# A change to a kernel

A Trainium2 kernel in raw Bass. Each change is traced through the code before it is run; then its result is given, and at the end why.

## The inputs

From the reference program:

~~~python
kernel_name = 'mk_adaln_attn_ffn_d2_seqx_r4_ca2e54'
~~~

The reference program's inputs, by name, type and shape:

~~~text
x: float32 [16, 256, 256]
fside_BxSxS_0: float32 [16, 256, 256]
itok_B_0_5: int32 [16]
itok_B_0_63: int32 [16]
condB_zX: float32 [16]
condB_zY: float32 [16]
condB_zR: float32 [16]
itok_B_0_15: int32 [16]
L0_cond_braak_embed: float32 [6, 256]
L0_attn_w_qkv: float32 [768, 256]
L0_attn_b_qkv: float32 [768]
L0_attn_w_out: float32 [256, 256]
L0_attn_b_out: float32 [256]
L0_cond2_W: float32 [64, 256, 256]
L0_cond2_b: float32 [64, 256]
L0_ffn_w_gate: float32 [704, 256]
L0_ffn_w_up: float32 [704, 256]
L0_ffn_w_down: float32 [256, 704]
L1_attn_g_norm: float32 [256]
L1_attn_W_qkv: float32 [256, 3072]
L1_attn_W_out: float32 [1024, 256]
L1_attn_pm: float32 [2, 16, 16, 64]
L1_cond2_fc1_w: float32 [1024, 256]
L1_cond2_fc1_b: float32 [1024]
L1_cond2_fc2_w: float32 [192, 1024]
L1_cond2_fc2_b: float32 [192]
L1_cond2_experts_w: float32 [16, 64, 1024]
L1_cond2_experts_b: float32 [16, 64]
L1_ffn_w_router: float32 [8, 256]
L1_ffn_W1: float32 [8, 1024, 256]
L1_ffn_b1: float32 [8, 1024]
L1_ffn_W2: float32 [8, 256, 1024]
L1_ffn_b2: float32 [8, 256]
L1_ffn_Ws1: float32 [1024, 256]
L1_ffn_bs1: float32 [1024]
L1_ffn_Ws2: float32 [256, 1024]
L1_ffn_bs2: float32 [256]
~~~

## The kernel

This version passes the check below. Parts that the changes do not touch are left out, as marked.

~~~python
from contextlib import ExitStack
import numpy as np
import concourse.bass as bass
from concourse import mybir
F32 = mybir.dt.float32
BF16 = mybir.dt.bfloat16
F32R = mybir.dt.float32r
U32 = mybir.dt.uint32
I32 = mybir.dt.int32
ALU = mybir.AluOpType
ACT = mybir.ActivationFunctionType
AX = mybir.AxisListType
B = 16
TOK = 4096
FFN = 704
# ... lines 16 to 20 left out
EPS = float(np.finfo(np.float32).eps)
class Steps:
    def __init__(self, sem):
        self.sem, self.n = sem, 0
    def up(self):
        self.n += 1
        return self.sem, 1
# ... lines 28 to 39 left out
        inst = e.matmul(out, l, r, start=k == 0, stop=k == len(pairs) - 1)
# ... lines 41 to 45 left out
def program(nc, a, out):
    ctx = ExitStack()
    with ctx:
        def sem(name):
            return ctx.enter_context(nc.semaphore(name))
        stage = []
        def tile(name, *shape, dt=F32):
            n = int(np.prod(shape))
            return folded(stage[0].enter_context(nc.sbuf_tensor(name, [128, n], dt))[:, :], shape)
# ... lines 55 to 65 left out
        banks = [ctx.enter_context(nc.psum_tensor(f"bank{i}", [128, 512], F32)) for i in range(8)]
# ... lines 67 to 80 left out
        s_const, l_ids = sem("s_const"), sem("l_ids")
        l_x = [sem(f"l_x{i}") for i in range(2)]
        s_v, s_a, s_p = sem("vector_step"), sem("scalar_step"), sem("gpsimd_step")
        vs, ac, po = Steps(s_v), Steps(s_a), Steps(s_p)
# ... lines 85 to 127 left out
        xn, ex = [xe[:, 0:FFN], xe[:, FFN:2 * FFN]], [xe[:, 2 * FFN:3 * FFN], xe[:, 3 * FFN:4 * FFN]]
# ... lines 129 to 132 left out
        l_wa, l_in, l_wc, l_bc, l_rw = sem("l_wa"), sem("l_in"), sem("l_wcat"), sem("l_bcat"), sem("l_rot")
        l_R = [sem(f"l_R{i}") for i in range(2)]
        l_wb = [sem(f"l_wb{i}") for i in range(2)]
        p_S, p_T, p_PV = sem("p_scores"), sem("p_turned"), sem("p_values")
        p_rsT, p_bc, p_wo, p_s0, p_p0, p_pv0, p_qk, p_v = (sem(f"p_{n}") for n in (
            "rsT", "bc", "wo0", "s0", "p0", "pv0", "qk0", "v0"))
        p_cat, p_txq, p_gu, p_th, p_dn, p_wt = (sem(f"p_{n}") for n in ("cat", "txq", "gu", "th", "dn", "wt"))
        v_mx, v_ri, v_on, v_xa, v_m0, v_n0, v_xlo, v_rq, v_V = (sem(f"v_{n}") for n in (
            "max", "ri", "on0", "xattn", "m0", "n0", "xlo", "rotread", "V0"))
        v_c2, v_st, v_xqlo, v_g, v_mul, v_hlo, v_xf, v_wlo = (sem(f"v_{n}") for n in (
            "c2", "steps", "xqlo", "gated", "mul", "hlo", "xffn", "wlo"))
        c_P, c_PT, c_rsT, c_bc, c_e0, c_pt0, c_x1, c_xq, c_th, c_h, c_wh = (sem(f"c_{n}") for n in (
            "P", "PT", "rsT", "bc", "e0", "pt0", "x1", "xq", "tanh", "hhi", "whi"))
        g_V, g_tq, g_rot, g_q = sem("g_V"), sem("g_tq"), sem("g_rot"), sem("g_quant")
# ... lines 147 to 369 left out
            def up(b, st, c):
                if not 0 <= b < B:
                    return
                k4 = 4 * b + 2 * st
                if c:
                    e.wait_ge(v_g, k4 + 1)
                elif st:
                    e.wait_ge(v_mul, k4)
                elif b + 3 < B:
                    e.wait_ge(c_e0, b + 4)
                else:
                    e.wait_ge(v_V, B)
                i = ((7, 5), (5, 6))[st][c]
                matmuls3(e, banks[i][:, 0:352], [
                    (cut(xqT, lambda x: x[:, k, st * 128:st * 128 + 128]),
                     cut(wuT, lambda x: x[:, k, c * 352:c * 352 + 352])) for k in range(2)]).then_inc(p_gu, 1)
# ... lines 386 to 471 left out
        def act_ab(e):
            def exps(P):
                if not 0 <= P < 8 * B:
                    return
                b, p = divmod(P, 8)
                mx, rs = mx0[b % 2], rs0[b % 2]
                if p == 0 and b >= 2:
                    e.wait_ge(p_rsT, b - 1)
                for g in range(2):
                    n = 2 * p + g
                    bank, dst = banks[2 * (P % 2) + g], Ph[P % 2][g]
                    e.wait_ge(v_mx, 2 * P + g + 1)
                    if P >= 2:
                        e.wait_ge(p_T, 2 * (P - 2) + g + 1)
                    e.activation(dst[:, 0, :], bank[:, 0:128], ACT.Exp, bias=mx[:, 0, n:n + 1], scale=1.0,
                                 accum_out=rs[:, 0, n:n + 1])
                    e.activation(dst[:, 1:3, :], bank[:, 128:384].rearrange("p (a n) -> p a n", a=2), ACT.Exp,
                                 bias=mx[:, 1, n:n + 1], scale=1.0, accum_out=rs[:, 1, n:n + 1]).then_inc(c_P, 1)
# ... lines 490 to 577 left out
            for b in range(-2, B + 2):
                for p in range(8):
# ... lines 580 to 582 left out
                    exps(P + 1)
# ... lines 584 to 603 left out
        def dve_ab(e):
# ... lines 605 to 622 left out
            def normal_out(b):
# ... lines 624 to 627 left out
                e.tensor_tensor(OT0, halves(4), OT0, ALU.mult).then_inc(v_on, 1)
            def add_attention(b):
# ... lines 630 to 632 left out
                for d in range(2):
                    inst = e.scalar_tensor_tensor(out=X[:, b, d, :], in0=halves(7)[:, d, :], scalar=b_out0[:, d:d + 1],
                                                  in1=X[:, b, d, :], op0=ALU.add, op1=ALU.add)
# ... lines 636 to 641 left out
            def first_norm(b):
# ... lines 643 to 649 left out
                e.tensor_scalar(P0[:, 0, :], P0[:, 0, :], st0[:, 4:5], None, ALU.mult)
                e.tensor_scalar(P0[:, 1, :], P0[:, 1, :], st0[:, 5:6], None, ALU.mult).then_inc(v_n0, 1)
# ... lines 652 to 656 left out
            def rotate(b, qk):
# ... lines 658 to 663 left out
                for eo in range(2):
                    inst = e.scalar_tensor_tensor(out=rt0[qk][:, eo, :, :], in0=pqk[:, eo:eo + 1, :].broadcast_to((128, 2, 256)),
                                                  scalar=b_qk0[:, 2 * qk + eo:2 * qk + eo + 1], in1=rot0[:, eo:eo + 2, :],
                                                  op0=ALU.add, op1=ALU.mult)
                inst.then_inc(v_rq, 1)
            def add_v(b):
# ... lines 670 to 676 left out
                for sub in range(2):
                    pv, bv = (x.rearrange("p (g s c d) -> p g s c d", g=4, s=2, c=4)[:, :, sub] for x in (
                        banks[7][:, :], b_v0.rearrange("p s n -> p (s n)")))
                    inst = e.tensor_tensor(Vp[b % 2][:, :, 4 * sub:4 * sub + 4, 16 * sub:16 * sub + 16], pv, bv, ALU.add)
                inst.then_inc(v_V, 1)
            def add_category(b):
# ... lines 683 to 687 left out
                e.tensor_tensor(c2.rearrange("p (s n) -> p s n", s=2), halves(5), bv, ALU.add).then_inc(v_c2, 1)
            def scales(i, P, W, src):
# ... lines 690 to 696 left out
                e.tensor_scalar(m, m, 1.0 / 6.0, 1e-12, ALU.mult, ALU.max).then_inc(*vs.up())
# ... lines 698 to 700 left out
                e.tensor_scalar(rs, rs, 1.0 - 2.0 ** -23, None, ALU.mult).then_inc(*vs.up())
            def steps(i, P, W, src):
                nb = W // 16
                r3 = qr[i % 2][0:P, 0:nb].rearrange("p (n o) -> p n o", o=1).broadcast_to((P, nb, 16))
                x, s = xn[i % 2][0:P, 0:W], ex[i % 2][0:P, 0:W]
                e.wait_ge(s_v, vs.n)
                e.tensor_tensor(x.rearrange("p (n k) -> p n k", k=16), src.rearrange("p (n k) -> p n k", k=16), r3,
                                ALU.mult).then_inc(*vs.up())
# ... lines 709 to 711 left out
                e.tensor_scalar(s, s, 1.0, MAGIC, ALU.max, ALU.mult).then_inc(v_st, 1)
# ... lines 713 to 723 left out
            def gated(b, st, c):
# ... lines 725 to 727 left out
                e.scalar_tensor_tensor(out=sg[c], in0=sg[c], scalar=1.0, in1=banks[5 + st + c][:, 0:352],
                                       op0=ALU.add, op1=ALU.mult).then_inc(v_g, 1)
            def multiply(b, st, c):
# ... lines 731 to 736 left out
                e.scalar_tensor_tensor(out=hb[st][:, c * 352:c * 352 + 352], in0=sg[c], scalar=0.5,
                                       in1=banks[i][:, 0:352], op0=ALU.mult, op1=ALU.mult).then_inc(v_mul, 1)
# ... lines 739 to 758 left out
            def add_ffn(b):
# ... lines 760 to 762 left out
                e.tensor_tensor(X[:, b], halves(6), X[:, b], ALU.add).then_inc(v_xf, 1)
# ... lines 764 to 789 left out
            for cols, scale in ((slice(0, 256), 0.25), (slice(256, 768), 1.0)):
                inst = e.scalar_tensor_tensor(out=w_qkv0[1][:, :, cols], in0=raw0[:, :, cols], scalar=scale,
                                              in1=w_qkv0[0][:, :, cols].bitcast(F32), op0=ALU.mult, op1=ALU.subtract)
            inst.then_inc(v_wlo, 1)
            e.tensor_scalar(b_qk0[:, 0:2], b_qk0[:, 0:2], 0.25, None, ALU.mult).then_inc(*vs.up())
# ... lines 795 to 843 left out
        def pool_ab(e):
            def first_query(b):
# ... lines 846 to 853 left out
                e.tensor_tensor(q0, X[:, b], bias, ALU.add).then_inc(g_tq, 1)
                e.wait_ge(g_tq, b + 1)
            def combine(b, qk):
# ... lines 857 to 863 left out
                e.wait_ge(s_p, po.n)
                e.tensor_tensor(QK0[:, 2 * qk + 1, :], rt[:, 0, 1, :], rt[:, 1, 1, :], ALU.add).then_inc(g_rot, 1)
                e.wait_ge(g_rot, 2 * b + qk + 1)
            def rounded(i, P, W):
                nb = W // 16
                x, s = xn[i % 2][0:P, 0:W], ex[i % 2][0:P, 0:W]
                m3 = qm[i % 2][0:P, 0:nb].rearrange("p (n o) -> p n o", o=1).broadcast_to((P, nb, 16))
                e.wait_ge(v_st, i + 1)
                e.tensor_tensor(x, x, s, ALU.add).then_inc(*po.up())
                e.wait_ge(s_p, po.n)
                e.tensor_tensor(x, x, s, ALU.subtract).then_inc(*po.up())
                e.wait_ge(s_p, po.n)
                f, k = divmod(i - NB, 3)
                if 0 < i <= NB:
                    e.wait_ge(p_wt, i)
                elif i > NB and k == 0:
                    e.wait_ge(p_th, 4 * f)
                elif i > NB and k == 1:
                    e.wait_ge(p_txq, f + 1)
                elif i > NB and k == 2:
                    e.wait_ge(p_th, 4 * f + 2)
                e.tensor_tensor(hq[0:P, 0:W].rearrange("p (n k) -> p n k", k=16),
                                x.rearrange("p (n k) -> p n k", k=16), m3, ALU.mult).then_inc(g_q, 1)
                e.wait_ge(g_q, i + 1)
            set_constants(e)
            e.wait_ge(s_const, 1)
            for i in range(2):
                e.memset(Vp[i], 0.0).then_inc(g_V, 1)
                e.wait_ge(g_V, i + 1)
            first_query(0)
            for n in range(8):
                rounded(n, *blocks[n][0].shape)
            for b in range(-1, B + 2):
                for p in range(8):
                    n = 8 * (b + 2) + p
                    if b == -1 and n < NB:
                        rounded(n, *blocks[n][0].shape)
                    if p == 0 and 0 <= b - 2 < B:
                        rounded(quant_of(b - 2, 1), 128, FFN)
                    if p == 1:
                        combine(b + 1, 0)
                        if 0 <= b - 2 < B:
                            rounded(quant_of(b - 2, 2), 128, FFN)
                    if p == 2:
                        combine(b + 1, 1)
                    if p == 3:
                        first_query(b + 2)
                    if p == 4 and 0 <= b - 1 < B:
                        rounded(quant_of(b - 1, 0), 128, 512)
        next_stage()
        w1, wo1, lap = pair("w1", 2, 3072), tile("wo1", 8, 256), tile("lap", 2, 256)
        gn, zs, pmv, eps1 = tile("gn", 2), tile("zs", 4, 16), tile("pmv", 8, 128), tile("eps1", 1)
        rot1 = tile("rot1", 3, 256)
        later = tile("later", 6144)
        raw1 = folded(later, (2, 3072))
        Q1 = [tile("Q1", 4, 2, 256), folded(later[:, 0:2048], (4, 2, 256))]
        V1 = [tile("V1", 2, 1024), folded(later[:, 2048:4096], (2, 1024))]
# ... lines 921 to 927 stand in the diff
        mx1, rs1 = [tile(f"mx1{i}", 4) for i in range(2)], [tile(f"rs1{i}", 4) for i in range(2)]
        l_c, l_co, l_pm = sem("l_c"), sem("l_co"), [sem(f"l_pm{i}") for i in range(2)]
# ... lines 930 to 937 stand in the diff
        proj_bank = (6, 7, 7, 6, 6, 7, 6, 7)
        def sync_c(e):
            e.wait_ge(v_xf, B)
            for dst, src in ((lap, "lap"), (gn, "gn")):
                e.dma_start(dst, a[src]).then_inc(l_c, 16)
            for i, src in enumerate(("zX", "zY", "zR")):
                e.dma_start(zs[:, i, :], a[src].broadcast_to((128, B))).then_inc(l_c, 16)
            for c in range(6):
                e.dma_start(raw1[:, :, 512 * c:512 * c + 512], a["w1"][:, :, 512 * c:512 * c + 512]).then_inc(l_w1[c // 2], 16)
            for dst, src in ((rot1, "rot1k"), (pmv[0:64], "pmv"), (wo1, "wo1")):
                e.dma_start(dst, a[src]).then_inc(l_co, 16)
            for i in range(2):
                e.dma_start(K1[i][:, :, 0:16], a["pmk"]).then_inc(l_pm[i], 16)
        def pe_c(e):
            def scores(t):
                if not 0 <= t < 8 * B:
                    return
                b, s = divmod(t, 8)
                j, par = s // 2, b % 2
                bank = [banks[2 * (t % 2) + g] for g in range(2)]
                if t >= 2:
                    e.wait_ge(c_PT1, 2 * t - 2)
                    e.wait_ge(v_PT1, t - 1)
                for g in range(2):
                    e.matmul(bank[g][:, 0:288].rearrange("p (o n) -> p o n", o=2), identb, mask(144), start=True, stop=False)
                if s == 0 and b < 2:
                    e.wait_ge(l_pm[b], 16)
                if s % 2 == 0:
                    e.wait_ge(g_r1, 8 * b + 2 * j + 2)
                for sg in range(2):
                    for eo in range(2):
                        for g in range(2):
                            at = 64 * (s % 2) + 32 * g
                            inst = e.matmul(bank[g][:, 144 * sg:144 * sg + 144],
                                            Q1[par][at:at + 32, j, eo, 128 * sg:128 * sg + 128],
                                            K1[par][at:at + 32, 4 * j + 2 * eo + sg, :], start=False, stop=sg == 1 and eo == 1)
                inst.then_inc(p_S1, 1)
            def turn_heads(t):
                if not 0 <= t < 8 * B:
                    return
                P = P1[t % 2]
                bank = [banks[2 * (t % 2) + g] for g in range(2)]
                e.wait_ge(g_n1, t + 1)
                outs = [(bank[0][:, 128 * sg:128 * sg + 128], P[:, 2 * sg, 16:144]) for sg in range(2)]
                outs.append((bank[0][0:64, 256:384], Pm1[t % 2]))
                turn(e, outs).then_inc(p_T1, 1)
                turn(e, [(bank[1][:, 128 * sg:128 * sg + 128], P[:, 2 * sg + 1, 16:144]) for sg in range(2)]
                     ).then_inc(p_T1, 1)
            def values(t):
                if not 0 <= t < 8 * B:
                    return
                b, s = divmod(t, 8)
                at = slice(128 * (s % 4), 128 * (s % 4) + 128)
                e.wait_ge(c_PT1, 2 * t + 2)
                e.wait_ge(v_PT1, t + 1)
                if s == 0:
                    e.wait_ge(c_V1, 4 * b + 4)
                if s % 4 == 0 and t:
                    e.wait_ge(c_O1, t // 4)
                    e.wait_ge(v_O1, t // 4)
                if t == 0:
                    e.wait_ge(l_co, 48)
                for sg in range(2):
                    e.matmul(banks[4 + sg][:, at], pmv[32 * sg:32 * sg + 32, s, :], PmT1[t % 2][32 * sg:32 * sg + 32, :],
                             start=True, stop=False)
                for sg in range(2):
                    for g in range(2):
                        h = 2 * s + g
                        inst = e.matmul(banks[4 + sg][64 * g:64 * g + 64, at], V1[b % 2][:, sg, 64 * h:64 * h + 64],
                                        PT1[t % 2][:, g, sg, :], start=False, stop=True)
                inst.then_inc(p_PV1, 1)
            def project(b, n):
                if not 0 <= b < B:
                    return
                j, qk = divmod(n, 2)
                if n == 0:
                    e.wait_ge(v_xrlo, b + 1)
                    if b:
                        e.wait_ge(c_V1, 4 * b - 1)
                elif n == 1:
                    if b:
                        e.wait_ge(c_V1, 4 * b)
                elif n == 2:
                    e.wait_ge(v_x1r, 8 * b + 2)
                elif n == 3:
                    if b + 1 < B:
                        e.wait_ge(v_t7, b + 2)
                    else:
# ... lines 1026 to 1032 stand in the diff
                    if b >= 2:
                        e.wait_ge(v_back, b - 1)
                    else:
                        e.wait_ge(v_x1r, 8 * b + 3)
                else:
                    e.wait_ge(v_x1r, 8 * b + n - 1)
                if b == 0:
                    e.wait_ge(v_w1, 2 * qk + 2)
                for eo in range(2):
                    c = qk * 1024 + eo * 512 + j * 128
                    inst = matmuls3(e, halves(proj_bank[n])[:, eo, :], [
                        (cut(w1, lambda x: x[:, k, c:c + 128]), cut(xr[b % 2], lambda x: x[:, k, :])) for k in range(2)])
                inst.then_inc(p_qk1, 1)
            def project_v(b, sg, c):
                if not 0 <= b < B:
                    return
                if b == 0:
                    e.wait_ge(v_w1, 6)
                if sg == 0:
                    e.wait_ge(v_x1r, 8 * b + 7 + c)
                else:
                    e.wait_ge(c_V1, 4 * b + c + 1)
                sl = slice(sg * 128, sg * 128 + 128)
                matmuls3(e, banks[6 + c][:, :], [
                    (cut(xr[b % 2], lambda x: x[:, k, sl]),
                     cut(w1, lambda x: x[:, k, 2048 + c * 512:2048 + c * 512 + 512])) for k in range(2)]
                ).then_inc(p_V1, 1)
            def back(b, d):
                if not 0 <= b < B:
                    return
                if d == 0:
                    e.wait_ge(c_O1, 2 * b + 2)
                    e.wait_ge(v_O1, 2 * b + 2)
                    if b + 2 < B:
                        e.wait_ge(v_x1r, 8 * (b + 2) + 3)
                    elif b:
                        e.wait_ge(v_back, b)
                matmuls(e, halves(7)[:, d, :], [(wo1[:, f, d * 128:d * 128 + 128], OT1[:, f, :])
                                                for f in range(8)]).then_inc(p_back, 1)
            def laplace(b):
                if not 0 <= b < B:
                    return
                if b == 0:
                    e.wait_ge(l_c, 80)
                    e.wait_ge(v_xf, B)
                else:
                    e.wait_ge(v_x1r, 8 * (b - 1) + 1)
                for w in range(2):
                    inst = matmuls(e, halves(6)[:, w, :], [(lap[:, k, w * 128:w * 128 + 128], X[:, b, k, :])
                                                           for k in range(2)])
                inst.then_inc(p_lap, 1)
            def squares(b):
                if not 0 <= b < B:
                    return
                e.wait_ge(c_sq, b + 1)
                if b:
                    e.wait_ge(v_x1r, 8 * (b - 1) + 4)
                matmuls(e, banks[6][:, 0:256], [(ones, fu[:, k, :]) for k in range(2)]).then_inc(p_one, 1)
            for b in range(-2, B + 1):
                for s in range(8):
                    t = 8 * b + s
                    scores(t + 1)
                    if s == 0:
                        project(b + 1, 0)
                    if s == 1:
                        laplace(b + 2)
# ... lines 1099 to 1105 stand in the diff
                        project(b + 1, 6)
                    if s == 6:
                        project_v(b + 1, 0, 0)
                    if s == 7:
                        project_v(b + 1, 1, 0)
                    turn_heads(t)
                    values(t - 1)
                    if s == 0:
                        project(b + 1, 1)
                    if s == 1:
                        project(b + 1, 2)
# ... lines 1117 to 1123 stand in the diff
                        project(b + 1, 7)
                    if s == 6:
                        project_v(b + 1, 0, 1)
                    if s == 7:
                        project_v(b + 1, 1, 1)
        def act_c(e):
            def exps(t):
                if not 0 <= t < 8 * B:
                    return
                if t >= 2:
                    e.wait_ge(p_T1, 2 * t - 2)
                for g in range(2):
                    bank = banks[2 * (t % 2) + g]
                    e.wait_ge(v_mx1, 2 * t + g + 1)
                    for sg in range(2):
                        n = 2 * sg + g
                        inst = e.activation(P1[t % 2][:, n, :], bank[:, 144 * sg:144 * sg + 144], ACT.Exp,
                                            bias=mx1[t % 2][:, 2 * g + sg:2 * g + sg + 1], scale=1.0,
                                            accum_out=rs1[t % 2][:, n:n + 1])
                inst.then_inc(c_P1, 1)
            def copy_turned(t):
                if not 0 <= t < 8 * B:
                    return
                bank = banks[2 * (t % 2)]
                e.wait_ge(p_T1, 2 * t + 1)
                if t >= 2:
                    e.wait_ge(p_PV1, t - 1)
                e.activation(PT1[t % 2][:, 0], bank[:, 0:256].rearrange("p (a n) -> p a n", a=2), ACT.Copy).then_inc(c_PT1, 1)
                e.activation(PmT1[t % 2][0:64], bank[0:64, 256:384], ACT.Copy).then_inc(c_PT1, 1)
            def out_copy(t):
                if not 0 <= t < 8 * B or t % 4 != 3:
                    return
                b, half = t // 8, t // 4 % 2
                e.wait_ge(p_PV1, t + 1)
                if b:
                    e.wait_ge(p_back, 2 * b)
                else:
                    e.wait_ge(v_w1, 6)
                e.activation(OT1[:, 4 * half:4 * half + 4, 0:128], quarters(4), ACT.Copy).then_inc(c_O1, 1)
            def values_copy(b, sg, c):
                if not 0 <= b < B:
                    return
                e.wait_ge(p_V1, 4 * b + 2 * sg + c + 1)
                if b >= 2:
                    e.wait_ge(p_PV1, 8 * (b - 1))
                e.activation(V1[b % 2][:, sg, 512 * c:512 * c + 512], banks[6 + c][:, :], ACT.Copy).then_inc(c_V1, 1)
            def square(b):
                if not 0 <= b < B:
                    return
                e.wait_ge(v_t7, b + 1)
                e.activation(fu, fa, ACT.Square).then_inc(c_sq, 1)
            def root(b):
                if not 0 <= b < B:
                    return
                e.wait_ge(p_one, b + 1)
                e.wait_ge(g_eps, 1)
                if b:
                    e.wait_ge(v_xn, b)
                e.activation(rt1, banks[6][:, 0:256], ACT.Ln, bias=eps1[:, 0:1], scale=1.0 / 256.0).then_inc(c_rt, 1)
                e.wait_ge(c_rt, 2 * b + 1)
                e.activation(rt1, rt1, ACT.Exp, scale=-0.5).then_inc(c_rt, 1)
            def x_high(b):
                if not 0 <= b < B:
                    return
                e.wait_ge(v_xn, b + 1)
                if b >= 2:
                    e.wait_ge(p_V1, 4 * (b - 1))
                e.activation(xr[b % 2][0], fa, ACT.Copy).then_inc(c_xr, 1)
            def split_weights(c):
                e.wait_ge(l_w1[c // 2], 32)
                e.activation(w1[0][:, :, 512 * c:512 * c + 512], raw1[:, :, 512 * c:512 * c + 512], ACT.Copy,
                             scale=0.125 if c < 2 else 1.0).then_inc(c_w1, 1)
# ... lines 1196 to 1204 stand in the diff
                        values_copy(b + 1, 0, 1)
                    copy_turned(t)
                    if s % 4 == 0:
                        out_copy(t - 1)
                    if s == 2:
                        square(b + 2)
                    if s == 5:
                        x_high(b + 2)
                    if s == 6:
                        values_copy(b + 1, 0, 0)
                    if s == 7:
                        values_copy(b + 1, 1, 0)
                    if b == -2 and s < 6:
                        split_weights(s)
        def dve_c(e):
            def maxima(t):
                if not 0 <= t < 8 * B:
                    return
                e.wait_ge(p_S1, t + 1)
                if t >= 2:
                    e.wait_ge(c_P1, t - 1)
                for g in range(2):
                    e.tensor_reduce(mx1[t % 2][:, 2 * g:2 * g + 2],
                                    banks[2 * (t % 2) + g][:, 0:288].rearrange("p (a n) -> p a n", a=2),
                                    AX.X, ALU.max, negate=True).then_inc(v_mx1, 1)
            def invert(t):
                if not 0 <= t < 8 * B:
                    return
                e.wait_ge(c_P1, t + 1)
                e.reciprocal(rs1[t % 2], rs1[t % 2]).then_inc(v_ri1, 1)
            def copy_turned(t):
                if not 0 <= t < 8 * B:
                    return
                e.wait_ge(p_T1, 2 * t + 2)
                if t >= 2:
                    e.wait_ge(p_PV1, t - 1)
                e.tensor_copy(PT1[t % 2][:, 1], banks[2 * (t % 2) + 1][:, 0:256].rearrange("p (a n) -> p a n", a=2)
                              ).then_inc(v_PT1, 1)
            def out_copy(t):
                if not 0 <= t < 8 * B or t % 4 != 3:
                    return
                b, half = t // 8, t // 4 % 2
                e.wait_ge(p_PV1, t + 1)
                if b:
                    e.wait_ge(p_back, 2 * b)
                else:
                    e.wait_ge(v_w1, 6)
                e.tensor_copy(OT1[:, 4 * half:4 * half + 4, 128:256], quarters(5)).then_inc(v_O1, 1)
            def rotate(b, n):
                if not 0 <= b < B:
                    return
                k, pp = 8 * b + n, halves(proj_bank[n])
                e.wait_ge(p_qk1, k + 1)
                if k == 0:
                    e.wait_ge(l_co, 48)
                if k >= 2:
                    e.wait_ge(g_r1, k - 1)
                e.tensor_tensor(ta1[n % 2], pp, rot1[:, 0:2, :], ALU.mult)
                e.tensor_tensor(tb1[n % 2], pp, rot1[:, 1:3, :], ALU.mult).then_inc(v_x1r, 1)
            def differences(b):
                if not 0 <= b < B:
                    return
                y, zR, zN = X[:, b], zs[:, 2, b:b + 1], zs[:, 3, b:b + 1]
                if b:
                    e.wait_ge(p_one, b)
                    e.wait_ge(v_xrlo, b)
                else:
                    e.wait_ge(s_v, vs.n)
                e.tensor_scalar(fa, y, zN, zR, ALU.mult, ALU.add).then_inc(*vs.up())
                e.tensor_tensor(fu[:, :, 1:255], y[:, :, 0:254], y[:, :, 2:256], ALU.add)
                e.tensor_scalar(fu[:, :, 0:1], y[:, :, 1:2], 2.0, None, ALU.mult)
                e.tensor_scalar(fu[:, :, 255:256], y[:, :, 254:255], 2.0, None, ALU.mult).then_inc(*vs.up())
            def field(b):
                if not 0 <= b < B:
                    return
                y, zX, zY = X[:, b], zs[:, 0, b:b + 1], zs[:, 1, b:b + 1]
                e.wait_ge(s_v, vs.n)
                e.tensor_tensor(fa, fa, y, ALU.mult).then_inc(*vs.up())
                e.scalar_tensor_tensor(out=fu, in0=y, scalar=-2.0, in1=fu, op0=ALU.mult, op1=ALU.add).then_inc(*vs.up())
                e.wait_ge(s_v, vs.n)
                e.scalar_tensor_tensor(out=fa, in0=fu, scalar=zY, in1=fa, op0=ALU.mult, op1=ALU.add).then_inc(*vs.up())
                e.wait_ge(s_v, vs.n)
                e.wait_ge(p_lap, b + 1)
                e.scalar_tensor_tensor(out=fa, in0=halves(6), scalar=zX, in1=fa, op0=ALU.mult, op1=ALU.add
                                       ).then_inc(v_t7, 1)
            def normalize(b):
# ... lines 1291 to 1299 stand in the diff
                if not 0 <= b < B:
                    return
                e.wait_ge(c_xr, b + 1)
                e.tensor_tensor(xr[b % 2][1], fa, xr[b % 2][0].bitcast(F32), ALU.subtract).then_inc(v_xrlo, 1)
            def add_back(b):
                if not 0 <= b < B:
                    return
                e.wait_ge(p_back, 2 * b + 2)
                e.tensor_tensor(X[:, b], halves(7), X[:, b], ALU.add).then_inc(v_back, 1)
            def split_weights(c):
                cols = slice(512 * c, 512 * c + 512)
                e.wait_ge(c_w1, c + 1)
                e.scalar_tensor_tensor(out=w1[1][:, :, cols], in0=raw1[:, :, cols], scalar=0.125 if c < 2 else 1.0,
                                       in1=w1[0][:, :, cols].bitcast(F32), op0=ALU.mult, op1=ALU.subtract
                                       ).then_inc(v_w1, 1)
            e.wait_ge(l_c, 80)
            e.tensor_scalar(zs[:, 3, :], zs[:, 2, :], -1.0, None, ALU.mult).then_inc(*vs.up())
            for b in range(-2, B + 1):
                for s in range(8):
                    t = 8 * b + s
                    invert(t)
                    if s == 1:
                        rotate(b + 1, 1)
# ... lines 1323 to 1328 stand in the diff
                    if s == 6:
                        rotate(b + 1, 7)
                    maxima(t + 1)
                    if s == 0:
                        rotate(b + 1, 0)
                    if s == 2:
                        rotate(b + 1, 3)
                    if s == 4:
                        rotate(b + 1, 4)
                    if s == 5:
                        rotate(b + 1, 6)
                    copy_turned(t)
                    if s % 4 == 0:
                        out_copy(t - 1)
                    if s == 0:
# ... lines 1344 to 1351 stand in the diff
                        split_weights(s)
        def pool_c(e):
            def normal(t):
                if not 0 <= t < 8 * B:
                    return
                P, r = P1[t % 2], rs1[t % 2].rearrange("p (n o) -> p n o", o=1)
                e.wait_ge(v_ri1, t + 1)
                e.tensor_tensor(P[:, :, 16:144], P[:, :, 16:144], r.broadcast_to((128, 4, 128)), ALU.mult).then_inc(*po.up())
                if t >= 2:
                    e.wait_ge(p_T1, 2 * t - 2)
                e.wait_ge(s_p, po.n)
                e.tensor_tensor(Pm1[t % 2].rearrange("p (n m) -> p n m", n=4), P[:, :, 0:16], r.broadcast_to((128, 4, 16)),
                                ALU.mult).then_inc(g_n1, 1)
                e.wait_ge(g_n1, t + 1)
            def combine(b, n):
                if not 0 <= b < B:
                    return
                j, qk = divmod(n, 2)
                k, ta, tb = 8 * b + n, ta1[n % 2], tb1[n % 2]
                e.wait_ge(v_x1r, k + 1)
                if b >= 2:
                    e.wait_ge(p_S1, 8 * (b - 1))
                elif b == 1:
                    e.wait_ge(v_w1, 6)
                if qk:
                    ta, tb = (x.rearrange("p m (g s) -> p m g s", g=2) for x in (ta, tb))
                    out = [K1[b % 2][:, 4 * j + 2 * eo:4 * j + 2 * eo + 2, 16:144] for eo in range(2)]
                else:
                    out = [Q1[b % 2][:, j, eo, :] for eo in range(2)]
                e.tensor_tensor(out[0], ta[:, 0], ta[:, 1], ALU.subtract).then_inc(*po.up())
                e.wait_ge(s_p, po.n)
                e.tensor_tensor(out[1], tb[:, 0], tb[:, 1], ALU.add).then_inc(g_r1, 1)
                e.wait_ge(g_r1, k + 1)
            e.wait_ge(v_xf, B)
            e.memset(eps1, EPS).then_inc(g_eps, 1)
            e.wait_ge(g_eps, 1)
            for b in range(-2, B + 1):
                for s in range(8):
                    t = 8 * b + s
                    normal(t)
                    if s == 0:
                        combine(b + 1, 0)
                    if s == 1:
                        combine(b + 1, 1)
                    if s == 2:
                        combine(b + 1, 2)
                        combine(b + 1, 3)
                    if s == 4:
                        combine(b + 1, 4)
                    if s == 5:
                        combine(b + 1, 5)
                        combine(b + 1, 6)
                    if s == 6:
                        combine(b + 1, 7)
        next_stage()
        stage.pop().close()
# ... lines 1408 to 1417 left out
        l_d, l_dw = sem("l_d"), [sem(f"l_dw{i}") for i in range(3)]
        l_f2c, l_e, l_y = sem("l_f2c"), [sem(f"l_e{i}") for i in range(2)], [sem(f"l_y{i}") for i in range(2)]
        p_upD, p_trD, p_dnD, p_tyD, p_rtD = (sem(f"p_{n}D") for n in ("up", "tr", "dn", "ty", "rt"))
        c_gD, c_f2, c_yr = (sem(f"c_{n}D") for n in ("g", "f2", "yr"))
        v_hD, v_xD, v_f2, v_RD, v_yD, v_lg = (sem(f"v_{n}D") for n in ("h", "x", "f2", "R", "y", "lg"))
        c_wD, v_wD, WD = c_w1, v_w1, 6
        fixed_d = ((f1, f1raw[0], 0), (f1, f1raw[1], 512), (f2a, f2araw, 0))
        def sync_d(e):
            e.wait_ge(v_back, B)
# ... lines 1427 to 1455 left out
            def up(b, n):
                if not 0 <= b < B:
                    return
                k = 4 * b + n
                e.wait_ge(v_xD, b + 1)
                if b == 0:
                    e.wait_ge(v_wD, WD + n // 2 + 1)
                if k >= 4:
                    e.wait_ge(c_gD, k - 3)
                for m in range(2):
                    f = 2 * n + m
                    inst = matmuls3(e, halves(n)[:, m, :], [
                        (cut(f1, lambda x: x[:, k_, f * 128:f * 128 + 128]), cut(xD[b % 2], lambda x: x[:, k_, :]))
                        for k_ in range(2)])
                inst.then_inc(p_upD, 1)
# ... lines 1471 to 1550 left out
        def dve_d(e):
# ... lines 1552 to 1575 left out
            def rows(b):
# ... lines 1577 to 1581 left out
                e.tensor_tensor(R[:, 2 * b:2 * b + 2, :], halves(6), sb, ALU.add).then_inc(v_RD, 1)
            def add_bias(b):
# ... lines 1584 to 1589 left out
                e.tensor_scalar(y[:, 0, :], py[:, 0, :], f2b[:, 0:1], None, ALU.add)
                e.tensor_scalar(y[0:64, 1, :], py[0:64, 1, :], f2b[0:64, 1:2], None, ALU.add)
                e.wait_ge(l_e[b % 2], 32 * (b // 2 + 1))
                e.tensor_scalar(y[64:128, 1, :], py[64:128, 1, :], eb[b % 2][64:128, cb:cb + 1], None, ALU.add
# ... lines 1594 to 1606 left out
            e.tensor_scalar(sb2, sb2, SCALE, None, ALU.mult).then_inc(*vs.up())
# ... lines 1608 to 1637 left out
        l_z, l_s, l_i = sem("l_z"), sem("l_s"), sem("l_i")
        l_ew1, l_ew2, l_er, l_ex, l_eb, l_o, l_cg = ([sem(f"l_{n}{i}") for i in range(k)] for n, k in (
            ("ew1", 2), ("ew2", 2), ("er", 2), ("ex", 2), ("eb", 2), ("o", 2), ("cg", 4)))
        l_out = sem("l_out")
        p_upE, p_trE, p_dnE, c_gE, v_hE, v_xT, v_oE = p_upD, p_trD, p_dnD, c_gD, v_hD, v_xD, v_RD
        c_w1E, v_w1E, c_w2E, v_w2E = c_w1, v_w1, sem("c_w2E"), sem("v_w2E")
        v_route, v_cb, p_rank, c_gate, g_const = sem("v_route"), sem("v_cb"), sem("p_rank"), sem("c_gate"), sem("g_const")
# ... lines 1645 to 1725 left out
            def up(m, n):
                par, u = m % 2, weights_of(m)
                w = w1e[u % 2]
                e.wait_ge(v_w1E, WE + u + 1)
                e.wait_ge(v_xT, tiles_done(m + 1))
                e.wait_ge(c_gE, quarters_done(m - 1) + n + 1)
                for i in range(2):
                    f = 2 * n + i
                    inst = matmuls3(e, halves(n)[:, i, :], [
                        (cut(w, lambda x: x[:, c, f * 128:f * 128 + 128]), cut(xTE[par], lambda x: x[:, c, :]))
                        for c in range(2)])
                inst.then_inc(p_upE, 1)
# ... lines 1738 to 1815 left out
        def dve_e(e):
# ... lines 1817 to 1837 left out
            def result(m):
                par, pr, r = m % 2, halves(5 + m % 2), m - B
                e.wait_ge(p_dnE, tiles_done(m + 1))
                if m < B:
                    x = R[:, 2 * m:2 * m + 2, :]
                    e.scalar_tensor_tensor(out=x, in0=pr, scalar=SCALE, in1=x, op0=ALU.mult, op1=ALU.add
                                           ).then_inc(v_oE, 1)
                else:
# ... lines 1846 to 1848 left out
                    e.tensor_tensor(oE[par], pr, bv, ALU.add).then_inc(v_oE, 1)
            def routing():
# ... lines 1851 to 1867 left out
                e.tensor_tensor(Mm, oh[0], oh[1], ALU.add).then_inc(v_route, 1)
# ... lines 1869 to 1878 left out
                for s in (1, 2, 4, 8, 16):
                    e.wait_ge(s_v, vs.n)
                    e.tensor_tensor(oth[:, s:32, :], cur[:, s:32, :], cur[:, 0:32 - s, :], ALU.add).then_inc(*vs.up())
# ... lines 1882 to 1886 left out
                e.tensor_scalar(pad, incl[:, 31, :], float(T - 1), None, ALU.add).then_inc(*vs.up())
# ... lines 1888 to 1895 left out
                for s in (1, 2, 4):
                    e.wait_ge(s_v, vs.n)
                    e.tensor_tensor(oth[:, s:8], cur[:, s:8], cur[:, 0:8 - s], ALU.add).then_inc(*vs.up())
# ... lines 1899 to 1906 left out
                e.tensor_tensor(flat(pos), flat(pos), flat(rank), ALU.add).then_inc(*vs.up())
                e.wait_ge(s_v, vs.n)
                e.tensor_tensor(pos, pos, eight(base), ALU.add).then_inc(*vs.up())
                for k in range(2):
                    e.wait_ge(s_v, vs.n)
                    e.tensor_tensor(pr8, pos, oh[k], ALU.mult).then_inc(*vs.up())
                    e.wait_ge(s_v, vs.n)
                    e.tensor_reduce(slf[:, k, :], pr8, AX.X, ALU.add).then_inc(*vs.up())
# ... lines 1915 to 1921 left out
                e.tensor_reduce(eidf, cmp_, AX.X, ALU.add).then_inc(*vs.up())
# ... lines 1923 to 1929 left out
            def gates():
                e.wait_ge(c_gate, 1)
                e.tensor_reduce(gs, gt, AX.X, ALU.add).then_inc(*vs.up())
# ... lines 1933 to 1935 left out
                e.scalar_tensor_tensor(out=G[:, 1, :], in0=G[:, 1, :], scalar=SCALE, in1=gs, op0=ALU.mult, op1=ALU.mult)
                e.tensor_scalar(G[:, 0, :], gs, SCALE, None, ALU.mult).then_inc(*vs.up())
            def combine(j):
                C = cbuf[j % 4]
                e.wait_ge(l_cg[j % 4], 32 * (j // 4 + 1))
                e.scalar_tensor_tensor(out=R[:, j, :], in0=C[0], scalar=G[:, 0, j:j + 1], in1=R[:, j, :],
                                       op0=ALU.mult, op1=ALU.add).then_inc(*vs.up())
                e.wait_ge(s_v, vs.n)
                e.scalar_tensor_tensor(out=R[:, j, :], in0=C[1], scalar=G[:, 1, j:j + 1], in1=R[:, j, :],
                                       op0=ALU.mult, op1=ALU.add).then_inc(v_cb, 1)
# ... lines 1946 to 2048 left out
def kernel(**inputs):
# ... lines 2050 to 2087 left out
    A["gn"] = g["L1_attn_g_norm"].reshape(2, 128).T
    ev = (np.arange(16)[:, None] * 64 + 2 * np.arange(32)[None, :]).ravel()
    cols = np.concatenate([ev, ev + 1, 1024 + ev, 1025 + ev, np.arange(2048, 3072)])
    A["w1"] = T2(g["L1_attn_W_qkv"][:, cols])
# ... lines 2092 to 2135 left out
~~~

## The check

Each version is built for the chip and then run in the instruction-level simulator with its race detector on. The run must end, and the outputs must be finite and agree with the reference within bounds. A version can fail by a data race, a semaphore race, a deadlock, NaN or inf, wrong values, a read of memory that it has not written, or a refusal by the build. The simulator fills memory that was never written with NaN and refuses most reads of bytes that still belong to an earlier tile.

## Change 1, to the kernel above

~~~diff
--- before.py
+++ after.py
@@ -921,7 +921,7 @@
         OT1 = folded(later[:, 4096:6144], (8, 256))
         K1 = [tile(f"K1{i}", 16, 144) for i in range(2)]
         xr = [pair(f"xr{i}", 2, 256) for i in range(2)]
-        fa, fu, rt1 = tile("fa", 2, 256), tile("fu", 2, 256), tile("rt1", 256)
+        fa, fu, rt1, rn1 = tile("fa", 2, 256), tile("fu", 2, 256), tile("rt1", 256), tile("rn1", 256)
         ta1, tb1 = [tile(f"ta1{i}", 2, 256) for i in range(2)], [tile(f"tb1{i}", 2, 256) for i in range(2)]
         P1, Pm1 = [tile(f"P1{i}", 4, 144) for i in range(2)], [tile(f"Pm1{i}", 64) for i in range(2)]
         PT1, PmT1 = [tile(f"PT1{i}", 2, 2, 128) for i in range(2)], [tile(f"PmT1{i}", 128) for i in range(2)]
@@ -930,8 +930,8 @@
         l_w1 = [sem(f"l_w1{c}") for c in range(3)]
         p_S1, p_T1, p_PV1, p_qk1, p_V1, p_lap, p_one, p_back = (sem(f"p_{n}") for n in (
             "S1", "T1", "PV1", "qk1", "V1", "lap", "one", "back"))
-        v_mx1, v_ri1, v_PT1, v_O1, v_t7, v_xn, v_xrlo, v_x1r, v_back, v_w1 = (sem(f"v_{n}") for n in (
-            "mx1", "ri1", "PT1", "O1", "t7", "xn", "xrlo", "x1r", "back", "w1"))
+        v_mx1, v_ri1, v_PT1, v_O1, v_t7, v_rn, v_xn, v_xrlo, v_x1r, v_back, v_w1 = (sem(f"v_{n}") for n in (
+            "mx1", "ri1", "PT1", "O1", "t7", "rn", "xn", "xrlo", "x1r", "back", "w1"))
         c_P1, c_PT1, c_V1, c_O1, c_sq, c_rt, c_xr, c_w1 = (sem(f"c_{n}") for n in (
             "P1", "PT1", "V1", "O1", "sq", "rt", "xr", "w1"))
         g_n1, g_r1, g_eps = sem("g_n1"), sem("g_r1"), sem("g_eps")
@@ -1026,7 +1026,7 @@
                         e.wait_ge(v_x1r, 8 * b + 1)
                 elif n == 4:
                     if b + 1 < B:
-                        e.wait_ge(c_rt, 2 * b + 3)
+                        e.wait_ge(v_rn, 2 * b + 3)
                     else:
                         e.wait_ge(v_x1r, 8 * b + 4)
                 elif n == 5:
@@ -1099,7 +1099,7 @@
                     if s == 2:
                         project(b + 1, 3)
                     if s == 3:
-                        back(b - 1, 1)
+                        squares(b + 2)
                     if s == 4:
                         project(b + 1, 4)
                     if s == 5:
@@ -1117,7 +1117,7 @@
                     if s == 2:
                         back(b - 1, 0)
                     if s == 3:
-                        squares(b + 2)
+                        back(b - 1, 1)
                     if s == 4:
                         project(b + 1, 5)
                     if s == 5:
@@ -1196,9 +1196,9 @@
             for b in range(-2, B + 1):
                 for s in range(8):
                     t = 8 * b + s
-                    if s == 4:
+                    exps(t + 1)
+                    if s == 3:
                         root(b + 2)
-                    exps(t + 1)
                     if s == 0:
                         values_copy(b, 1, 1)
                     if s == 7:
@@ -1291,9 +1291,19 @@
                 if not 0 <= b < B:
                     return
                 e.wait_ge(c_rt, 2 * b + 2)
+                if b:
+                    e.wait_ge(v_xn, b)
+                e.scalar_tensor_tensor(out=rn1, in0=banks[6][:, 0:256], scalar=256.0 * EPS, in1=rt1,
+                                       op0=ALU.add, op1=ALU.mult).then_inc(v_rn, 1)
+                e.wait_ge(v_rn, 2 * b + 1)
+                e.scalar_tensor_tensor(out=rn1, in0=rn1, scalar=-0.5 / 256.0, in1=rt1, op0=ALU.mult, op1=ALU.mult
+                                       ).then_inc(*vs.up())
+                e.wait_ge(s_v, vs.n)
+                e.scalar_tensor_tensor(out=rn1, in0=rn1, scalar=1.5, in1=rt1, op0=ALU.add, op1=ALU.mult).then_inc(v_rn, 1)
+                e.wait_ge(v_rn, 2 * b + 2)
                 e.wait_ge(v_t7, b + 1)
                 for k in range(2):
-                    inst = e.scalar_tensor_tensor(out=fa[:, k, :], in0=fa[:, k, :], scalar=gn[:, k:k + 1], in1=rt1,
+                    inst = e.scalar_tensor_tensor(out=fa[:, k, :], in0=fa[:, k, :], scalar=gn[:, k:k + 1], in1=rn1,
                                                   op0=ALU.mult, op1=ALU.mult)
                 inst.then_inc(v_xn, 1)
             def x_low(b):
@@ -1323,6 +1333,7 @@
                     if s == 2:
                         rotate(b + 1, 2)
                     if s == 4:
+                        normalize(b + 2)
                         add_back(b - 1)
                     if s == 5:
                         rotate(b + 1, 5)
@@ -1344,8 +1355,6 @@
                         differences(b + 2)
                     if s == 1:
                         field(b + 2)
-                    if s == 4:
-                        normalize(b + 2)
                     if s == 5:
                         x_low(b + 2)
                     if b == -2 and s < 6:
~~~

### Trace

1. The diff in order.
 - Tile `rn1` is added: [128, 256] F32, 1 KiB per partition.
 - Semaphore `v_rn` is added.
 - `project(b, 4)`, bank 6, waits on `v_rn >= 2b+3` in place of `c_rt >= 2b+3`.
 - On PE at s = 3, `squares(b+2)` (bank 6) moves ahead of `turn_heads`, and `back(b-1, 1)` (bank 7) moves behind `values`.
 - On ScalarE, `root(b+2)` moves from the head of s = 4 to s = 3, after `exps(t+1)`.
 - `normalize` gains three VectorE instructions over bank 6, `rt1` and `rn1`, and its last pair reads `rn1`.
 - On VectorE, `normalize(b+2)` moves to s = 4 ahead of `add_back` and `maxima(t+1)`.

2. Operands. The first new instruction has in0 = `banks[6][:, 0:256]` and in1 = `rt1` in SBUF. That is one PSUM tensor input, fp32, [128, 256] on each side, with an SBUF output, and the Trainium skill's PSUM page allows one PSUM tensor for VectorE. The other two read only SBUF, every operand starting at partition 0. `rn1` is written whole before it is read. The tile adds 1 KiB and the semaphore adds one; the totals cannot be formed from the printed lines.

3. Who fills bank 6 before the new read? `squares(b)` writes columns 0:256 and raises `p_one`. ScalarE `root(b)` waits `p_one >= b+1`, runs Ln on the bank (`c_rt` = 2b+1), waits for it, then runs Exp (`c_rt` = 2b+2). `normalize(b)` waits `c_rt >= 2b+2`, so Ln has completed before VectorE reads the same bank. The two readers do not collide, and `rt1` is finished.

4. Who overwrites bank 6 next? After `squares(b+2)` the next bank 6 writer on PE is `project(b+1, 4)`. With its argument called q = b+1, it waits `v_rn >= 2q+3` = 2(q+1)+1, which is the first increment of `normalize(q+1)`, the bank read itself.
 - First trip, b = -1, q = 0: it waits for 3. `normalize(0)` gives 1 and 2, `normalize(1)` gives 3.
 - Middle, q = 7: 17, the first increment of `normalize(8)`.
 - q = 14: 31, the first of `normalize(15)`; the total is 32.
 - q = 15 takes the else branch, `v_x1r >= 8*15+4`, since no squares exist for 16.
 What about `squares(0)` at b = -2, with no project 4 behind it? The next writer is `project(0, 0)`... `laplace(1)` comes at b = -1, s = 1, after it. `project(0, 0)` waits `v_xrlo >= 1`; `x_low(0)` follows `normalize(0)` on VectorE, and its input `c_xr` came from `v_xn`, itself behind the `v_rn` wait. The bank read is done.

5. Does the earlier `squares` overwrite a bank still read? It follows `project(b+1, 3)` on bank 6 and waits `v_x1r >= 8(b+1)+4`, i.e. rotate 3 of image b+1, which VectorE issues at s = 2. For `squares(0)`, `c_sq` follows `v_t7`, and that increment is on the bank 6 read in `field`. Both closed.

6. Bank 7 and the later `back(b-1, 1)`. It follows `back(b-1, 0)`, whose wait `v_x1r >= 8(b+1)+3` covers rotate 2. No other bank 7 matmul lies between s = 2 and the end of s = 3. The next, `project(b+1, 5)`, waits `v_back >= b` for b+1 >= 2, which is `add_back(b-1)`. `back` reads `OT1`; the next `out_copy` (at s = 4, t-1 = 8b+3) waits `p_back >= 2b`, both halves of b-1. The move leaves these orders intact.

7. Can s = 3 and s = 4 lock? Take b = 0, t = 3.
 - PE: `scores(4)` waits `c_PT1 >= 6` and `v_PT1 >= 3`, from `copy_turned(2)` at s = 2. `squares(2)` waits `c_sq >= 3`, from `square(2)` at ScalarE s = 2, which needs `v_t7 >= 3` from `field(2)` at s = 1; and `v_x1r >= 12` from VectorE s = 2.
 - ScalarE: `exps(4)` needs `p_T1 >= 6`, from `turn_heads(2)`, and `v_mx1` 9 and 10 from `maxima(4)` at VectorE s = 3. `maxima(4)` needs only `scores(4)` and `c_P1 >= 3`. Then `root(2)` needs `p_one >= 3` from `squares(2)`, which PE issues before `turn_heads(3)`, and `v_xn >= 2` from the previous iteration.
 - VectorE s = 3 ends with `copy_turned(3)`, needing `turn_heads(3)` on PE. That needs `g_n1 >= 4`, from Pool after `invert(3)`, already issued. No item of this chain waits on VectorE s = 4.
 - VectorE s = 4: `invert(4)` needs `exps(4)`; `normalize(2)` needs `root(2)`, already ahead of everything at ScalarE s = 4. `add_back(-1)` returns; for b = 1, `add_back(0)` needs `back(0, 1)` at the end of PE s = 3.
 - PE s = 4: `project(1, 4)` waits `v_rn >= 5`, from `normalize(2)`, and nothing in that function needs PE s = 4.
 Every edge points to earlier work.
 At b = -2 only the guarded stages run: `squares(0)`, `root(0)`, `normalize(0)` follow the same order. At b = 14 and later `root`, `squares` and `normalize` return.

8. Hazards on `rt1` and `rn1`. `root(b)` waits `v_xn >= b`; the last pair of `normalize(b-1)` comes after `v_rn >= 2b`, which follows the third instruction, the last reader of `rt1`. Overwriting `rt1` is therefore ordered. Within `normalize`: second waits `v_rn >= 2b+1`; third waits `s_v` at the second's count; the pair waits `v_rn >= 2b+2`. The VectorE page says its DRAIN does not make a same-engine read-after-write safe, and each such pair has a semaphore here. Reuse of `rn1` next image is behind `v_xn >= b`.

9. `fa` and `fu`. `square(b)` reads `fa`; `normalize` overwrites it after `c_sq` → PE → `p_one` → ScalarE → `c_rt`. `x_high` waits `v_xn`, and `differences` of the next image waits `v_xrlo`, which followed `c_xr`. `fu` is rewritten behind `p_one`. Nothing opened by the move.

10. Semaphores. `v_rn` is raised by VectorE only, two per image, in queue order; VectorE is strict FIFO. `s_v` counts come from `vs.up()` in program order, and the one new use sits between `field` and the next `differences`, with its own wait. No wait can be met by two different increments.

11. Values. Let v = S/256 + EPS. rt1 = exp(-0.5 ln v). First: (S + 256·EPS)·rt1 = 256·v·rt1. Second: times -0.5/256 and rt1 gives -0.5·v·rt1². Third: (1.5 - 0.5·v·rt1²)·rt1, a Newton step for 1/sqrt(v). With rt1 near the root the bracket is near 1, so accuracy improves; nothing can divide by zero. `ones` is left out, but Ln already used the same scale 1/256 on this bank.

12. Weighing. The riskiest new access is the VectorE read of bank 6, between ScalarE's Ln and PE's `project(b, 4)`. It is closed by `e.wait_ge(c_rt, 2 * b + 2)` before and `e.wait_ge(v_rn, 2 * b + 3)` after. The reordering at s = 3 and 4 yields no cycle, and the formula is right. The unseen remainder includes the SBUF total, raised by 1 KiB. The forecast is that the version passes.

Verdict before the run: it passes the check (chance of passing: 93 in 100).

### Result

The version passed the check. It also gave the right result on a Trainium2 chip.

## Why change 1 passed

A near version deadlocked:

~~~text
DeadlockException: Deadlock detected!
simulate(): machine quiescent with 20 timeline(s) still parked — deadlock:
  Core 0: PE waits for DVE, DVE waits for PE.
  Core 0: PE is stuck at I-25950 (EventSemaphore, just before k
~~~

From that version to this one:

~~~diff
--- before.py
+++ after.py
@@ -1100,5 +1100,5 @@
                         project(b + 1, 3)
                     if s == 3:
-                        back(b - 1, 1)
+                        squares(b + 2)
                     if s == 4:
                         project(b + 1, 4)
@@ -1118,5 +1118,5 @@
                         back(b - 1, 0)
                     if s == 3:
-                        squares(b + 2)
+                        back(b - 1, 1)
                     if s == 4:
                         project(b + 1, 5)
@@ -1197,7 +1197,7 @@
                 for s in range(8):
                     t = 8 * b + s
-                    if s == 4:
+                    exps(t + 1)
+                    if s == 3:
                         root(b + 2)
-                    exps(t + 1)
                     if s == 0:
                         values_copy(b, 1, 1)
@@ -1334,4 +1334,5 @@
                         rotate(b + 1, 2)
                     if s == 4:
+                        normalize(b + 2)
                         add_back(b - 1)
                     if s == 5:
@@ -1355,6 +1356,4 @@
                     if s == 1:
                         field(b + 2)
-                    if s == 4:
-                        normalize(b + 2)
                     if s == 5:
                         x_low(b + 2)
~~~

The riskiest spot is the wait of `project(b + 1, 4)` on PE at s = 4. `e.wait_ge(v_rn, 2 * b + 3)` now needs VectorE to have read bank 6 in `normalize(b + 2)`, named here by the loop's b.

The rule comes from the code: an engine's queue runs in order, so the awaited increment must not stand behind an instruction that needs the waiting matmul.

This version issues `normalize(b + 2)` before `add_back(b - 1)`, `maxima(t + 1)` and `rotate(b + 1, 4)`. Its `c_rt` comes from `root`, whose only wait on PE is `p_one`, from `squares` at PE's s = 3.

In the near version `normalize(b + 2)` stood after `rotate(b + 1, 4)`, which waits `e.wait_ge(p_qk1, k + 1)`. At b = -1, `project(0, 4)` needs `v_rn >= 3`, given by `normalize(1)`, while `rotate(0, 4)` ahead of it needs `p_qk1 >= 5`, given by `project(0, 4)`. That is the cycle in "PE waits for DVE, DVE waits for PE". It is likely the pair behind I-25950, which the message does not map to a line.

The old `c_rt` wait was met by ScalarE, so the late `normalize` did no harm there. By the code, moving `normalize` breaks the cycle; the `squares`, `back` and `root` moves alone do not. Those separate variants are not run.

The trace in hindsight. The forecast was right. Step 7 decided it: `normalize(2)` depends on `root(2)` and on work of s = 3, and "nothing in that function needs PE s = 4". It checked `invert(4)` ahead of `normalize(2)`, but did not name `rotate(b + 1, 4)`, an instruction that must stay behind it. Step 4's counts hold on recount: 3, 17 and 31, with a total of 32. The pass settles the open SBUF total of steps 2 and 12, and `ones`, left open in step 11, was adequate for the check.

To carry over. When a wait moves from one engine's increment to another's, list everything queued ahead of the new increment and check that none of it needs the waiting instruction's own result or anything queued behind that instruction.
